# A change to a kernel

A Trainium2 kernel in raw Bass. Each change is traced through the code before it is run; then its result is given, and at the end why.

## The inputs

From the reference program:

~~~python
kernel_name = 'mk_sandwich_d2_jaxref_r8_96af5b'
~~~

The reference program's inputs, by name, type and shape:

~~~text
L0_attn_hidden_states: float32 [2, 512, 512]
L0_attn_in_proj_w: float32 [10304, 512]
L0_attn_conv_weight: float32 [6144, 4]
L0_attn_conv_bias: float32 [6144]
L0_attn_dt_bias: float32 [64]
L0_attn_A_log: float32 [64]
L0_attn_D: float32 [64]
L0_attn_norm_weight: float32 [4096]
L0_attn_out_proj_w: float32 [512, 4096]
L0_ffn_gate_t: int32 [1792, 512]
L0_ffn_up_t: int32 [1792, 512]
L0_ffn_down_t: int32 [512, 1792]
L0_ffn_gate_s: float32 [1792]
L0_ffn_up_s: float32 [1792]
L0_ffn_down_s: float32 [512]
L1_attn_Wq: float32 [512, 512]
L1_attn_bq: float32 [512]
L1_attn_Wk: float32 [512, 512]
L1_attn_bk: float32 [512]
L1_attn_Wv: float32 [512, 512]
L1_attn_bv: float32 [512]
L1_attn_Wo: float32 [512, 512]
L1_attn_bo: float32 [512]
L1_ffn_gate_w: float32 [512, 8]
L1_ffn_expert_w: float32 [8, 512, 512]
~~~

## The kernel

This version passes the check below. Parts that the changes do not touch are left out, as marked.

~~~python
import numpy as np
import concourse.bass as bass
from concourse import mybir
from concourse.alu_op_type import AluOpType as ALU
from contextlib import ExitStack
F32 = mybir.dt.float32
F32R = mybir.dt.float32r
BF16 = mybir.dt.bfloat16
I32 = mybir.dt.int32
U32 = mybir.dt.uint32
ACT = mybir.ActivationFunctionType
AX = mybir.AxisListType.X
P = 128
DM = 512
KT = DM // P
NB, L = 2, 512
NT = NB * L // P
CH = L // P
EPS = 1e-5
H, HP, NS, G, KC = 64, 64, 128, 8, 4
HG = H // G
GI = HG * HP
CT = GI // P + 2
# ... lines 24 to 27 left out
AH, HD = 32, 16
AT = DM // P
# ... lines 30 to 39 left out
        self.sem, self.n = sem, 0
# ... lines 41 to 44 left out
def program(nc, hidden, w_conv, w_gate, w_dt, conv_w, conv_b, dt_bias, A_log, Dskip, norm_w, w_out,
            ff_gu, ff_dn, gate_s, up_s, down_s, wq, wk, bqk, wv, bv, wo, bo, gate_w, expert_w, out):
    ctx = ExitStack()
    with ctx:
        def sb(name, shape, dt=F32, stack=ctx):
            return stack.enter_context(nc.sbuf_tensor(name, shape, dt))
        def sem(name):
            return ctx.enter_context(nc.semaphore(name))
        banks = ctx.enter_context(nc.psum_tensor("banks", [P, 8, 512], F32))
        def bk(i):
            return banks[:, i, :]
# ... lines 56 to 68 left out
        ident = sb("ident", [P, P])
        ones = sb("ones", [P, P])
        upto = sb("upto", [P, P])
        after = sb("after", [P, P], F32R)
# ... lines 73 to 128 left out
        dn = sf("dn", [P, 2, DM], F32R)
# ... lines 130 to 132 left out
        dsb = sf("dsb", [P, DM])
        fth = sf("fth", [P, 2, L])
        fh = sf("fh", [P, 2, L])
        hidf = sf("hidf", [P, 2, L])
        hidh = sf("hidh", [P, 2, NB * L], F32R)
        hidl = sf("hidl", [P, 2, NB * L], F32R)
        B.close()
        C = ExitStack()
        def sc(name, shape, dt=F32):
            return sb(name, shape, dt, C)
        v = sc("v", [P, NT, AH * VW + HD])
# ... lines 144 to 150 stand in the diff
        awr = prob[:, :, :, :].rearrange("p a b l -> p (a b) l")
        identb = sc("identb", [P, P], BF16)
        future = sc("future", [P, P], BF16)
        kz = sc("kz", [P, 2, 2, 2, L], F32R)
        aqr = sc("aqr", [P, 2, KT, P])
        aqh = sc("aqh", [P, 2, KT, P], F32R)
# ... lines 157 to 171 stand in the diff
        rw = sc("rw", [P, KT, NE])
        which = sc("which", [P, NE])
        tilesat = sc("tilesat", [P, NE])
        earlier = sc("earlier", [P, NE, NE])
# ... lines 176 to 242 left out
        gate_ps, up_ps, f_tanh, f_part, hid_ready, down_ps, down_added = (sem(s) for s in ("gate_ps", "up_ps", "f_tanh", "f_part", "hid_ready", "down_ps", "down_added"))
        aq_in, awr_in, v_ps, v_f, sel_ready = (sem(s) for s in (
# ... lines 245 to 252 stand in the diff
        r_dve, r_act = (sem(s) for s in ("r_dve", "r_act"))
        lg_ps, ch_ready, rank_ps, place_ready, list_ps, list_ready = (sem(s) for s in (
# ... lines 255 to 265 left out
        xnd = nc.dram_tensor("xnd", (NB * L, DM), F32).ap()
        yd = nc.dram_tensor("yd", (PAIRS + SLOT_TILES * P, DM), F32).ap()
# ... lines 268 to 281 left out
        def norm_wait(eng, q, what, n):
            eng.wait_ge(nsem[what], NT * (q - 1 if what in ("var0", "rstd0", "out", "x") else q) + n)
# ... lines 284 to 295 left out
        def products(o, terms, first=True, last=True):
# ... lines 297 to 327 left out
        def conv_made(g, s, last):
            return NB * CT * g + CT + sum(len(conv_tiles(r, last)) for r in range(s))
        def entered(g, i):
            return (CH - 1) * NB * g + (CH - 1) * (i // CH)
        QUADS = AT * NB * 2
        UNITS = 8 * QUADS
# ... lines 334 to 342 left out
        def heads_of(quad):
            t, b, u = quad // 4, quad // 2 % 2, quad % 2
# ... lines 345 to 357 stand in the diff
        POOL_LOWS, DVE_LOWS = (2, 3, 4, 5, 6), (0, 1)
        def expert_high(e):
            n = E_ORDER.index(e)
            nc.scalar.wait_ge(ew_in[n % 4], 16 * (n // 4) + 16)
            for k in range(KT):
                nc.scalar.copy(ewh[:, e, k, :], eraw[e][:, k, :]).then_inc(e_hi, 1)
# ... lines 364 to 371 stand in the diff
            with eng.Fori(1, G - 1) as g:
                for s in range(NT):
                    step(g, s, False, False)
            for s in range(NT + 2):
                step(G - 1, s, False, True)
        def heads(row):
            return cur[:, row, :].unsqueeze(2).to_broadcast([P, HG, HP])
        @block.sync
        def _(sp):
# ... lines 381 to 404 left out
            with sp.Fori(0, G - 1) as g:
# ... lines 406 to 408 left out
                sp.dma_start(conv_stage(1), w_conv[bass.ds(g + 1, 1)]).then_inc(wc_in, 16)
# ... lines 410 to 412 left out
                sp.dma_start(gate_stage, w_gate[bass.ds(g + 1, 1)]).then_inc(wg_in, 16)
                grown_load(g, 5)
                sp.wait_ge(wg_lo, KT * g + 2 * KT)
                sp.dma_start(out_stage, w_out[bass.ds(g + 1, 1)]).then_inc(wo_in, 16)
# ... lines 417 to 435 left out
            if STAGES >= 2:
# ... lines 437 to 439 left out
                with sp.Fori(0, FP - 1) as f:
                    sp.wait_ge(gu_cast, KT * f + KT)
                    sp.dma_start(gur[:, :, :, :, :], ff_gu[bass.ds(f + 1, 1)]).then_inc(gu_in, 16)
                    sp.wait_ge(dn_cast, 2 * f + 2)
                    sp.dma_start(dnr[:, :, :], ff_dn[bass.ds(f + 1, 1)]).then_inc(dn_in, 16)
            if STAGES >= 3:
                sp.dma_start(awr, wv).then_inc(awr_in, 16)
                sp.dma_start(aqr[:, 0, :, :], wq[0]).then_inc(aq_in, 16)
                sp.dma_start(aqr[:, 1, :, :], wk[0]).then_inc(aq_in, 16)
                sp.dma_start(abqk[:, :, :], bqk).then_inc(small_in, 16)
                sp.dma_start(abv[:, :], bv.partition_broadcast(P)).then_inc(small_in, 16)
                sp.dma_start(abo[:, :], bo.partition_broadcast(P)).then_inc(wide_in, 16)
# ... lines 452 to 461 stand in the diff
                    if n >= 4:
                        sp.wait_ge(ew_in[n % 4], 16 * (n // 4))
# ... lines 464 to 470 stand in the diff
                sp.wait_ge(o_tr, QUADS)
                for e in LATE:
# ... lines 473 to 490 left out
        def norm_round(q, n):
# ... lines 492 to 503 left out
            at = d.n
            i = n - 1
            if q and 0 <= i < NT:
                norm_wait(nc.vector, q, "rstd0", i + 1)
                nc.vector.tensor_scalar(acc[:, i, :], entering(q, i), mv[:, 0, i, 0:1], rs[:, 0, i:i + 1],
                                        ALU.subtract, ALU.mult).then_inc(nsem["out"], 1)
            i = n - lag - 1
            if q < STAGES and 0 <= i < NT:
                norm_wait(nc.vector, q, "rstd1", i + 1)
                nc.vector.tensor_scalar(acc[:, i, :], x[:, i, :], mv[:, 1, i, 0:1], rs[:, 1, i:i + 1],
                                        ALU.subtract, ALU.mult).then_inc(nsem["xn"], 1)
            if moments:
                nc.vector.wait_ge(d.sem, at)
                for w, i in moments:
                    at = d.inc(nc.vector.bn_aggr(mv[:, w, i, :], stats[:, w, i, :]))
                nc.vector.wait_ge(d.sem, at)
                for w, i in moments:
                    nc.vector.tensor_scalar(ve[:, w, i:i + 1], mv[:, w, i, 1:2], EPS, None,
                                            ALU.add).then_inc(nsem[("var0", "var1")[w]], 1)
# ... lines 523 to 527 left out
        def norm_vector(q, start=0, after=None):
            lag, made = 4 if q else 2, CH if q == 1 else 0
# ... lines 530 to 539 left out
        def norm_pool(q, n):
# ... lines 541 to 544 left out
            if q and 0 <= i < NT:
                norm_wait(nc.gpsimd, q, "out", i + 1)
                nc.gpsimd.tensor_tensor(x[:, i, :], x[:, i, :], acc[:, i, :], ALU.add).then_inc(nsem["x"], 1)
# ... lines 548 to 570 left out
        def _(pool):
# ... lines 572 to 575 left out
            pool.affine_select(out=ident[:, :], in_=ones[:, :], compare_op=ALU.is_equal, fill=0.0, base=0,
                               pattern=[[-1, P]], channel_multiplier=1).then_inc(consts, 1)
            pool.affine_select(out=upto[:, :], in_=ones[:, :], compare_op=ALU.is_ge, fill=0.0, base=0,
                               pattern=[[1, P]], channel_multiplier=-1).then_inc(consts, 1)
            pool.affine_select(out=after[:, :], in_=ones[:, :], compare_op=ALU.is_gt, fill=0.0, base=0,
                               pattern=[[-1, P]], channel_multiplier=1).then_inc(consts, 1)
# ... lines 582 to 592 left out
            def step(g, s, first, last):
                if not (first and s < 2):
# ... lines 595 to 598 left out
                    pool.tensor_tensor(ysq[:, 0, :], ysq[:, 0, :], ysq[:, 1, :], ALU.add).then_inc(sum_ready, 1)
# ... lines 600 to 612 left out
                if s >= 1 and 1 <= c < CH - 1:
                    pool.wait_ge(yo_ready, entered(g, i) + c)
                    pool.tensor_tensor(pair(state[:, :]), pair(state[:, :]), heads(2 * NT + i),
                                       ALU.mult).then_inc(sdec_ready, 1)
                if s == 0:
                    pool.wait_ge(cur_ready, 2 * g + 1)
                if s < NT:
# ... lines 620 to 623 left out
                    pool.tensor_tensor(pair(dtx[:, :]), tokens, heads(s), ALU.mult).then_inc(dtx_ready, 1)
                    if s % CH < CH - 1:
# ... lines 626 to 628 left out
                        pool.tensor_tensor(pair(xdec[:, :]), tokens, heads(NT + s), ALU.mult).then_inc(xdec_ready, 1)
# ... lines 630 to 655 left out
            if STAGES >= 2:
                norm_wait(pool, 1, "tr", NT)
                pool.memset(acc[:, :, :], 0.0).then_inc(consts, 1)
                if STAGES >= 3:
                    c = Count(sel_ready)
                    def made(instruction):
                        c.inc(instruction)
                        pool.wait_ge(sel_ready, c.n)
                    def counting(o, pattern, first, by_lane=0):
                        return pool.iota(o, pattern=pattern, base=first, channel_multiplier=by_lane,
                                         allow_small_or_imprecise_dtypes=True)
                    made(counting(which[:, :], [[1, NE]], 0))
                    made(counting(tilesat[:, :], [[P, NE]], 0))
                    made(counting(tileno[:, :], [[1, SLOT_TILES]], 0))
                    made(counting(tilerow[:, :], [[P, SLOT_TILES]], 0))
                    made(counting(lane[:, :], [[0, 1]], 0, 1))
                    made(counting(block1[:, :, :], [[1, NT], [NT, TOP]], 1))
                    made(counting(unused[:, :], [[P, SLOT_TILES]], PAIRS + P, 1))
                    made(counting(futf[:, :], [[1, P]], 0))
                    made(pool.tensor_copy(lanes[:, :], futf[:, :]))
                    made(pool.memset(futf[:, :], 0.0))
                    made(pool.affine_select(out=futf[:, :], in_=futf[:, :], compare_op=ALU.is_ge, fill=-1e30, base=0,
# ... lines 678 to 698 stand in the diff
                    for w in range(2):
                        pool.wait_ge(aq_hi, w + 1)
                        low(pool, aql[:, w, :, :], aqr[:, w, :, :], aqh[:, w, :, :]).then_inc(aq_lo, 1)
                for n in range(-2, ROUNDS):
# ... lines 703 to 705 left out
                    if i < NT:
                        pool.wait_ge(down_added, 4 + NT * (FP - 1) + i + 1)
                        pool.tensor_tensor(acc[:, i, :], acc[:, i, :], dsb[:, :], ALU.mult).then_inc(f_scaled, 1)
# ... lines 709 to 731 stand in the diff
                            low(pool, aql[:, w, :, :], aqr[:, w, :, :], aqh[:, w, :, :]).then_inc(aq_lo, 1)
                lows = [(e, k) for e in POOL_LOWS for k in range(KT)]
                for e, k in lows[:KT]:
                    expert_low(pool, e, k).then_inc(e_lo_pool, 1)
                for n in range(ROUNDS):
                    norm_pool(3, n)
                    expert_low(pool, *lows[n + KT]).then_inc(e_lo_pool, 1)
                for e, k in lows[KT + ROUNDS:]:
                    expert_low(pool, e, k).then_inc(e_lo_pool, 1)
                def gather(j):
                    if j >= 4:
                        pool.wait_ge(rows_in[j % 4], 16 * (j // 4))
                    pool.indirect_dma_start(xg[:, j % GATHERED, :], None, xnd[:, :], bass.IndirectOffsetOnAxis(
# ... lines 745 to 764 left out
        def _(act):
            for i in range(NT):
                norm_high(0, i)
                if i == KT - 1:
                    act.wait_ge(wdt_in, 16)
                    nc.scalar.copy(wdth, wdt).then_inc(wdt_hi, 1)
                    act.wait_ge(wc_in, 16)
                if i >= KT - 1 and i < 2 * KT - 1:
                    k = i - KT + 1
                    nc.scalar.copy(wch[:, k, :], conv_stage(0)[:, k, :]).then_inc(wc_hi, 1)
            def first_tap(n, q):
# ... lines 776 to 778 left out
                nc.scalar.activation(tap[:, q % 2, :], bk(CONV_BANKS[q % 2]), ACT.Identity,
                                     bias=parg[:, CT * KC + q:CT * KC + q + 1],
                                     scale=parg[:, KC * q + KC - 1:KC * q + KC]).then_inc(tap0, 1)
# ... lines 782 to 786 left out
            def gate_tanh(n, bank):
                act.wait_ge(gate_ready, n)
                at_least(act, gate_used, n - 1)
                nc.scalar.activation(gt, bk(bank), ACT.Tanh, scale=0.5).then_inc(tg_ready, 1)
            def weights_high(f):
                act.wait_ge(gu_in, 16 * f + 16)
                for k in range(KT):
                    nc.scalar.copy(gu[:, k, :, :, :], gur[:, k, :, :, :]).then_inc(gu_cast, 1)
            def step(g, s, first, last):
# ... lines 796 to 801 left out
                if s == 2:
# ... lines 803 to 805 left out
                    for k in range(KT):
                        nc.scalar.copy(woh[:, k, :], out_stage[:, k, :]).then_inc(wo_hi, 1)
# ... lines 808 to 837 left out
                if not (first and s < 2):
                    act.wait_ge(ss_ps, NT * g + i + 1)
                    at_least(act, rg_ready, NT * g + i - 1)
                    nc.scalar.activation(ssv[:, i % 2:i % 2 + 1], bk(4)[:, 0:1], ACT.Identity, bias=epsc[:, 0:1],
                                         scale=1.0 / GI).then_inc(ssv_ready, 1)
# ... lines 843 to 851 left out
                if not (first and s == 0) and s <= NT:
                    act.wait_ge(yn_ready, NT * g + s)
                    at_least(act, o_ready, NT * g + s - 1)
                    nc.scalar.copy(ynTh[:, :, :], kt(bk(6))).then_inc(ynT_hi, 1)
# ... lines 856 to 864 left out
            def gate_high(g):
                at_least(act, gate_ready, NT * g)
                act.wait_ge(wg_in, 16 * g + 16)
                for k in range(KT):
                    nc.scalar.copy(wgh[:, k, :], gate_stage[:, k, :]).then_inc(wg_hi, 1)
            def out_scale(g):
                act.wait_ge(wo_in, 16 * g + 16)
                for k in range(KT):
                    nc.scalar.activation(out_stage[:, k, :], out_stage[:, k, :], ACT.Copy,
                                         scale=parg[:, CT * KC + CT + k:CT * KC + CT + k + 1]).then_inc(wo_scaled, 1)
            for b in range(NB):
                act.wait_ge(dt_ps, b + 1)
                nc.scalar.copy(dtT[0:H, b, :], bk(5 + b)[0:H, :]).then_inc(dt_t, 1)
# ... lines 878 to 901 left out
            group_steps(act, step)
            for i in range(CH, NT):
                norm_high(1, i)
            if STAGES >= 2:
                def weights(t):
# ... lines 907 to 912 stand in the diff
                    act.wait_ge(dn_in, 16 * f + 16)
                    for k in range(2):
                        nc.scalar.copy(dn[:, k, :], dnr[:, k, :]).then_inc(dn_cast, 1)
                def hidden_pair(f, first, last=False):
# ... lines 917 to 920 left out
                    for q in range(4):
                        act.wait_ge(gate_ps, 4 * f + q + 1)
                        nc.scalar.activation(fth[:, q % 2, :], bk(q % 2), ACT.Tanh,
                                             scale=fscg[:, 0, q % 2:q % 2 + 1]).then_inc(f_tanh, 1)
                        if q == 2 and not last:
                            down_high(f)
                        if q % 2:
                            for r in (q - 1, q):
                                act.wait_ge(hid_f, 4 * f + r + 1)
                                nc.scalar.copy(hid_part(hidh, r), hidf[:, r % 2, :]).then_inc(hid_hi, 1)
                        if q == 1 and last:
# ... lines 932 to 934 left out
                            for k in range(KT):
                                nc.scalar.copy(awh[:, k, :], awr[:, k, :]).then_inc(aw_hi, 1)
                            weights(0)
                hidden_pair(0, True)
                with act.Fori(1, FP - 1) as f:
                    hidden_pair(f, False)
                hidden_pair(FP - 1, False, True)
            if STAGES >= 3:
                norm_scalar(2)
                act.wait_ge(v_ps, NT)
                act.wait_ge(awr_in, 32)
                for k in range(KT):
# ... lines 947 to 964 stand in the diff
                    if w >= 0:
                        quad, qi, p2 = unit(w)
# ... lines 967 to 970 left out
                        nc.scalar.copy((pA, pB)[hf][:, 2 * p2, qi % 2, 0:kw], bk(4)[:, 0:kw]).then_inc(pt_a, 1)
                    if n < UNITS:
                        quad, qi, p2 = unit(n)
# ... lines 974 to 978 left out
                            e = nc.scalar.activation(prob[:, n % 2, j, 0:kw], scores(n)[:, j, :], ACT.Exp,
                                                     bias=nmax[:, n % 2, j:j + 1])
# ... lines 981 to 991 stand in the diff
                for i in range(NT + 5):
                    if i < NT:
                        act.wait_ge(at_ps, i + 1)
                        nc.scalar.copy(attTh[:, i % 2, :], bk(i % 2)).then_inc(at_hi, 1)
                    if i == 1:
                        act.wait_ge(pv_ps, 2 * QUADS)
                        act.wait_ge(o_tr, QUADS)
# ... lines 999 to 1001 left out
                    if j >= 0:
# ... lines 1003 to 1005 left out
                        nc.scalar.copy(xnT[:, j % 2, :], bk(2 + j % 2)).then_inc(nsem["hi"], 1)
# ... lines 1007 to 1009 left out
                for j in range(SLOT_TILES + 1):
                    if j < SLOT_TILES:
# ... lines 1012 to 1014 left out
                        nc.scalar.copy(xgT[:, j % 2, 0, :], bk(j % 2)).then_inc(xg_hi, 1)
                    i = j - 1
                    if i >= 0:
# ... lines 1018 to 1020 left out
                        nc.scalar.copy(yb[:, i % 4, :], bk(2 + i % 2)).then_inc(yb_out, 1)
        @block.vector
        def _(dve):
            def taps_of(g):
                nc.vector.tensor_copy(parg[:, :], par[:, bass.ds(g, 1), :].rearrange("p a b -> p (a b)")).then_inc(par_ready, 1)
# ... lines 1026 to 1030 left out
            def convolve(n, q):
                dve.wait_ge(tap0, n + 1)
                for k in range(KC - 2, -1, -1):
# ... lines 1034 to 1036 left out
                    nc.vector.scalar_tensor_tensor(tap[:, q % 2, sh:L], bk(CONV_BANKS[q % 2])[:, 0:L - sh],
                                                   parg[:, KC * q + k:KC * q + k + 1],
                                                   tap[:, q % 2, sh:L], ALU.mult, ALU.add).then_inc(taps, 1)
            def silu(n, q, b):
                dve.wait_ge(tanh_ready, n + 1)
                nc.vector.scalar_tensor_tensor(xbc[:, q, b * L:(b + 1) * L], th[:, :], 1.0,
                                               tap[:, q % 2, :], ALU.add, ALU.mult).then_inc(xbc_ready, 1)
# ... lines 1044 to 1046 left out
            def gate_made(n, bank, b, j):
                dve.wait_ge(tg_ready, n)
                nc.vector.scalar_tensor_tensor(gate_kept(b, j), gt.rearrange("p (a t) -> p a t", a=4), 1.0,
                                               bk(bank).rearrange("p (a t) -> p a t", a=4), ALU.add, ALU.mult).then_inc(gate_used, 1)
# ... lines 1051 to 1078 left out
            for u in range(2):
                rows = slice(HP * u, HP * u + HP)
# ... lines 1081 to 1090 left out
            def step(g, s, first, last):
# ... lines 1092 to 1175 left out
                if not (first and s < 2):
                    dve.wait_ge(o_ready, NT * g + i + 1)
                    dve.wait_ge(rg_ready, NT * g + i + 1)
                    nc.vector.scalar_tensor_tensor(acc[:, i % NT, :], bk(1), rg[:, i % 2:i % 2 + 1], acc[:, i % NT, :],
                                                   ALU.mult, ALU.add).then_inc(out_added, 1)
# ... lines 1181 to 1183 left out
            if STAGES >= 2:
                dve.wait_ge(small_in, 16 * 10)
                chain(nc.vector.tensor_scalar(fsc[:, 0, :], gus[:, 0, :], 0.5, None, ALU.mult))
                nc.vector.tensor_tensor(fsc[:, 1, :], fsc[:, 0, :], gus[:, 1, :], ALU.mult).then_inc(f_part, 1)
            norm_vector(1, NT)
            if STAGES >= 2:
# ... lines 1190 to 1192 left out
                def add_down(f, b):
                    for i in range(b * CH, (b + 1) * CH):
                        dve.wait_ge(down_ps, NT * f + i + 1)
                        nc.vector.tensor_tensor(acc[:, i, :], acc[:, i, :], bk(4 + i % 4), ALU.add).then_inc(down_added, 1)
# ... lines 1197 to 1199 left out
                def hidden(f, q, first):
# ... lines 1201 to 1203 left out
                    nc.vector.scalar_tensor_tensor(fh[:, q % 2, :], fth[:, q % 2, :], 1.0, bk(q % 2), ALU.add,
                                                   ALU.mult).then_inc(f_part, 1)
                    dve.wait_ge(f_part, 4 * f + q + 2)
                    dve.wait_ge(up_ps, 4 * f + q + 1)
                    nc.vector.scalar_tensor_tensor(hidf[:, q % 2, :], fh[:, q % 2, :],
                                                   fscg[:, 1, q % 2:q % 2 + 1], bk(2 + q % 2),
                                                   ALU.mult, ALU.mult).then_inc(hid_f, 1)
# ... lines 1211 to 1213 left out
                def hidden_pair(f, first):
                    if not first:
                        dve.wait_ge(hid_ready, 4 * f)
                    nc.vector.tensor_copy(fscg[:, :, :], fsc[:, :, bass.ds(2 * f, 2)]).then_inc(fsc_ready, 1)
# ... lines 1218 to 1236 left out
                with dve.Fori(1, FP - 1) as f:
# ... lines 1238 to 1240 left out
                def values(i):
                    dve.wait_ge(v_ps, i + 1)
                    nc.vector.tensor_tensor(v[:, i, 0:AH * VW].rearrange("p (h d) -> p h d", h=AH)[:, :, 0:HD],
                                            bk(2 + i % 2).rearrange("p (h d) -> p h d", h=AH),
                                            abv[:, :].rearrange("p (h d) -> p h d", h=AH), ALU.add).then_inc(v_f, 1)
# ... lines 1246 to 1248 left out
            if STAGES >= 3:
                def lows(m, w):
# ... lines 1251 to 1265 stand in the diff
                        nc.vector.tensor_reduce(nmax[:, n % 2, :], scores(n), AX, ALU.max, negate=True).then_inc(max_ready, 1)
                    w = n - 2
                    if 0 <= w < UNITS:
                        quad, qi, p2 = unit(w)
# ... lines 1270 to 1273 left out
                        nc.vector.tensor_copy((pA, pB)[hf][:, 2 * p2 + 1, qi % 2, 0:kw], bk(5)[:, 0:kw]).then_inc(pt_v, 1)
# ... lines 1275 to 1280 left out
                    if n % 8 == O_BACK % 8 and quad >= 0:
# ... lines 1282 to 1286 left out
                        nc.vector.reciprocal(prec[:, :, :], back[:, :, :, HD]).then_inc(prec_ready, 1)
                        dve.wait_ge(prec_ready, quad + 1)
                        nc.vector.tensor_tensor(
                            att[:, b * CH:(b + 1) * CH, HD * ch:HD * (ch + 4)].rearrange("p c (h d) -> p c h d", h=4),
                            back[:, :, :, 0:HD],
# ... lines 1292 to 1302 stand in the diff
                        dve.wait_ge(at_hi, i + 1)
                        low(nc.vector, attTl[:, i % 2, :], bk(i % 2), attTh[:, i % 2, :]).then_inc(at_lo, 1)
                    if i >= 1:
                        dve.wait_ge(ao_ps, i)
                        nc.vector.tensor_tensor(acc[:, i - 1, :], bk(6 + (i - 1) % 2), abo[:, :], ALU.add).then_inc(ao_ready, 1)
# ... lines 1308 to 1312 left out
                dve.wait_ge(sel_ready, SEL)
                chain(nc.vector.tensor_tensor(earlier[:, :, :], spread(which[:, :], [NE, NE], 1), spread(which[:, :], [NE, NE], 2),
                                              ALU.is_lt))
                chain(nc.vector.tensor_scalar(earlier[:, :, :], earlier[:, :, :], float(P), None, ALU.mult))
# ... lines 1317 to 1324 left out
                flat = topf[:, :, :].rearrange("p i c -> p (i c)")
# ... lines 1326 to 1328 left out
                nc.vector.tensor_tensor(chosen[:, :, :], oh[:, :, 0, :], oh[:, :, 1, :], ALU.add).then_inc(ch_ready, 1)
                dve.wait_ge(ch_ready, 1)
                nc.vector.tensor_reduce(number[:, :], chosen[:, :, :].rearrange("p i e -> p e i"), AX, ALU.add).then_inc(ch_ready, 1)
# ... lines 1332 to 1357 left out
                nc.vector.tensor_scalar(expert_of[:, 0:SLOT_TILES], lt[:, 0, :], -1.0, None, ALU.add).then_inc(list_ready, 1)
# ... lines 1359 to 1362 left out
                nc.vector.tensor_scalar(row_from[:, :], lti[:, :], NB * L - 1, None, ALU.bitwise_and).then_inc(list_ready, 1)
# ... lines 1364 to 1366 left out
                nc.vector.tensor_scalar(row_to[:, :], lt[:, 2, :], float(-P), None, ALU.add).then_inc(list_ready, 1)
# ... lines 1368 to 1370 left out
            if STAGES >= 4:
                nc.vector.tensor_tensor(rt[:, 0, :], lg8[:, :, 1], lg8[:, :, 0], ALU.subtract).then_inc(r_dve, 1)
                for j in range(SLOT_TILES):
                    dve.wait_ge(xg_hi, j + 1)
                    low(nc.vector, xgT[:, j % 2, 1, :], bk(j % 2), xgT[:, j % 2, 0, :]).then_inc(xg_lo, 1)
                    if j == 0:
                        dve.wait_ge(r_act, 1)
                        nc.vector.tensor_scalar(rt[:, 3, :], rt[:, 1, :], 1.0, None, ALU.add).then_inc(r_dve, 1)
# ... lines 1379 to 1381 left out
                        nc.vector.tensor_tensor(rt[:, 3, :], rt[:, 2, :], rt[:, 1, :], ALU.mult).then_inc(r_dve, 1)
# ... lines 1383 to 1394 left out
        def _(pe):
            mat = nc.tensor.matmul
# ... lines 1397 to 1419 left out
            def step(g, s, first, last):
# ... lines 1421 to 1526 left out
            for n, mask in enumerate((after[:, :].bitcast(F32), ones[:, :])):
                mat(bk(3 + n), mask, per[:, 0:NT, :].rearrange("p c h -> p (c h)"), start=True, stop=True).then_inc(dt_cum, 1)
# ... lines 1529 to 1587 left out
            if STAGES >= 3:
                def values(i):
# ... lines 1590 to 1592 left out
                    tok = slice(i * P, (i + 1) * P)
# ... lines 1594 to 1599 left out
                        norm_turn(2, i)
                    if i >= 2:
                        values(i - 2)
# ... lines 1603 to 1634 stand in the diff
                    pe.wait_ge(pt_v, 8 * quad + 4 * hf + 4)
                    if hf == 0 and quad:
                        pe.wait_ge(att_ready, quad)
                    probs = (pA, pB)[hf]
                    for c in range(2 * hf + 2):
                        lo = max(c - 2 * hf, 0)
                        for h in range(4):
                            rows = slice(32 * h, 32 * h + 32)
                            m = mat(bk(6)[rows, (2 * hf + lo) * P:(2 * hf + 2) * P].rearrange("p (c q) -> p c q", q=P),
                                    v[:, b * CH + c, VW * (ch + h):VW * (ch + h) + 32],
                                    probs[:, h, lo:2, c * P:(c + 1) * P], start=(c == 0), stop=(c == 2 * hf + 1))
# ... lines 1646 to 1664 stand in the diff
                            o, many = scores(n)[:, heads[0]:heads[1], :], heads[1] - heads[0]
                            mat(o, qs[:, quad % 2, p2, qi * P:kw], kz[:, quad % 2, p2, heads[0]:heads[1], 0:kw], start=True, stop=False)
                            m = mat(o[:, :, kw - P:kw], identb[:, :], future[:, :].unsqueeze(1).to_broadcast([P, many, P]),
                                    start=False, stop=True)
                        m.then_inc(s_ready, 1)
                    w = n - 2
                    if 0 <= w < UNITS:
                        pe.wait_ge(exp_ready, w + 1)
                        for j in range(2):
                            if w:
                                pe.wait_ge((pt_a, pt_v)[j], w)
                            for c in range(unit(w)[1] + 1):
                                m = pe.transpose(bk(4 + j)[:, c * P:(c + 1) * P], prob[:, w % 2, j, c * P:(c + 1) * P], ident[:, :])
                            m.then_inc(pt_ps, 1)
                    quad = n // 8
                    if n % 8 == A_AHEAD and quad < QUADS:
# ... lines 1681 to 1684 left out
                    if n % 8 == O_BACK % 8 and quad >= 0:
                        pe.wait_ge(o_out, quad + 1)
                        for c in range(CH):
                            m = pe.transpose(bk(6)[:, c * P:(c + 1) * P], osb[:, c * P:(c + 1) * P], ident[:, :])
# ... lines 1689 to 1695 stand in the diff
                            pe.wait_ge(att_ready, QUADS)
                        if i >= 2:
                            pe.wait_ge(at_lo, i - 1)
                        for k in range(KT):
                            m = pe.transpose(bk(i % 2)[:, k * P:(k + 1) * P], att[:, i, k * P:(k + 1) * P], ident[:, :])
                        m.then_inc(at_ps, 1)
                    if 1 <= i <= NT:
# ... lines 1703 to 1707 left out
                        cols = [slice(k * P, (k + 1) * P) for k in range(KT)]
                        products(bk(6 + j % 2), [(attTh[:, j % 2, c], attTl[:, j % 2, c], awh[:, k, :], awl[:, k, :])
                                                 for k, c in enumerate(cols)]).then_inc(ao_ps, 1)
# ... lines 1711 to 1729 left out
                mat(bk(6)[:, 0:NE], ones[:, :], number[:, :], start=True, stop=True).then_inc(rank_ps, 1)
# ... lines 1731 to 1772 left out
def kernel(**inputs):
# ... lines 1774 to 1776 left out
    def rows(w):
# ... lines 1778 to 1822 left out
~~~

## The check

Each version is built for the chip and then run in the instruction-level simulator with its race detector on. The run must end, and the outputs must be finite and agree with the reference within bounds. A version can fail by a data race, a semaphore race, a deadlock, NaN or inf, wrong values, a read of memory that it has not written, or a refusal by the build. The simulator fills memory that was never written with NaN and refuses most reads of bytes that still belong to an earlier tile.

## Change 1, to the kernel above

~~~diff
--- before.py
+++ after.py
@@ -144,7 +144,7 @@
         pA = sc("pA", [P, 4, 2, 2 * P])
         pB = sc("pB", [P, 4, 2, L])
         osb = sc("osb", [P, L])
-        kst = sc("kst", [P, 2, L], F32R)
+        under_qs = sc("under_qs", [P, 2, L])
         qs = sc("qs", [P, 2, 2, L], F32R)
         att = acc
         prob = sc("prob", [P, 2, 2, L])
@@ -157,15 +157,12 @@
         aql = sc("aql", [P, 2, KT, P], F32R)
         qh = sc("qh", [P, 2, L], F32R)
         ql = sc("ql", [P, 2, L], F32R)
-        selz = sc("selz", [P, 4, 4, P], F32R)
         abv = sc("abv", [P, DM])
         futf = sc("futf", [P, P])
-        fold = sc("fold", [P, 2, HD])
-        spare = sc("spare", [P, 352 + 4 * DM])
+        spare = sc("spare", [P, 384 + 8 * DM])
         awh = sc("awh", [P, KT, DM], F32R)
         awl = sc("awl", [P, KT, DM], F32R)
         abo = sc("abo", [P, DM])
-        head = sc("head", [P, 2])
         nmax = sc("nmax", [P, 2, 2])
         prec = sc("prec", [P, CH, 4])
         abqk = sc("abqk", [P, 2, AT])
@@ -245,8 +242,8 @@
             "aq_in", "awr_in", "v_ps", "v_f", "sel_ready"))
         aw_hi, aw_lo, aq_hi, aq_lo = (sem(s) for s in ("aw_hi", "aw_lo", "aq_hi", "aq_lo"))
         wide_in = sem("wide_in")
-        qk_ps, qk_h, qk_l, st_ps, st_k, st_q, kpad = (sem(s) for s in (
-            "qk_ps", "qk_h", "qk_l", "st_ps", "st_k", "st_q", "kpad"))
+        qk_ps, qk_h, qk_l, q_scaled = (sem(s) for s in ("qk_ps", "qk_h", "qk_l", "q_scaled"))
+        qk_in = [sem(f"qk_in{n}") for n in range(2)]
         s_ready, max_ready, exp_ready, pt_ps, pt_a, pt_v, pv_ps, o_out, o_tr, prec_ready, att_ready = (sem(s) for s in (
             "s_ready", "max_ready", "exp_ready", "pt_ps", "pt_a", "pt_v", "pv_ps", "o_out", "o_tr", "prec_ready", "att_ready"))
         at_ps, at_hi, at_lo, ao_ps, ao_ready = (sem(s) for s in ("at_ps", "at_hi", "at_lo", "ao_ps", "ao_ready"))
@@ -345,13 +342,9 @@
             return b, t * HT + 4 * u
         def pieces(n):
             m, s = n // 16, n % 16
-            for at, what in ((0, ("k", 0, 1)), (1, ("k", 1, 1)), (2, ("q", 0, 1)), (3, ("q", 1, 1))):
-                if s == at:
-                    return (m,) + what
-            for at, what in ((5, ("proj", 0, 0)), (6, ("proj", 0, 1)), (8, ("proj", 1, 0)), (9, ("proj", 1, 1)),
-                             (11, ("k", 0, 0)), (12, ("k", 1, 0)), (13, ("q", 0, 0)), (14, ("q", 1, 0))):
-                if s == at and m + 1 < AT * NB:
-                    return (m + 1,) + what
+            for w, at in ((0, (3, 4, 5, 6)), (1, (8, 9, 10, 11))):
+                if s in at and m + 1 < AT * NB:
+                    return m + 1, w, at.index(s)
             return None
         EARLY, LATE = (2, 3, 4, 5, 6), (0, 1)
         E_ORDER = EARLY + LATE + (NE - 1,)
@@ -364,8 +357,10 @@
         def expert_low(eng, e, k):
             eng.wait_ge(e_hi, KT * E_ORDER.index(e) + k + 1)
             return low(eng, ewl[:, e, k, :], eraw[e][:, k, :], ewh[:, e, k, :])
-        ORDER = (("k", 0), ("k", 1), ("q", 0), ("q", 1))
-        SEL = 9 + 8 + 2 + 4 * 8
+        SEL = 9 + 4 + 1
+        STACK = 2 * (3 + 3 * 2)
+        def stacked(quad):
+            return 16 * STACK * (quad // 2 + 1)
         def group_steps(eng, step):
             for s in range(NT):
                 step(0, s, True, False)
@@ -452,10 +447,29 @@
                 sp.dma_start(rw[:, :, :], gate_w).then_inc(wide_in, 16)
                 sp.wait_ge(aw_lo, KT)
                 sp.dma_start(awr, wo).then_inc(awr_in, 16)
-                with sp.Fori(0, AT - 1) as t:
-                    sp.wait_ge(aq_lo, 2 * t + 2)
-                    sp.dma_start(aqr[:, 0, :, :], wq[bass.ds(t + 1, 1)]).then_inc(aq_in, 16)
-                    sp.dma_start(aqr[:, 1, :, :], wk[bass.ds(t + 1, 1)]).then_inc(aq_in, 16)
+                for m in range(AT * NB):
+                    for u in range(2):
+                        quad = 2 * m + u
+                        if quad >= 2:
+                            sp.wait_ge(s_ready, 8 * (quad - 1))
+                        for w in range(2):
+                            sp.wait_ge(qk_l, 2 * m + w + 1)
+                            for p2 in range(2):
+                                of = 32 * (2 * u + p2)
+                                for r, part in enumerate((qh, ql, qh) if w == 0 else (qh, qh, ql)):
+                                    if w == 0:
+                                        sp.dma_start(qs[32 * r:32 * r + 32, quad % 2, p2, :].bitcast(F32), part[of:of + 32, w, :].bitcast(F32)
+                                                     ).then_inc(qk_in[quad % 2], 16)
+                                    else:
+                                        for j in range(2):
+                                            row, at = of + HD * j, 32 * r + HD * j
+                                            sp.dma_start(kz[at:at + HD, quad % 2, p2, j, :].bitcast(F32), part[row:row + HD, w, :].bitcast(F32)
+                                                         ).then_inc(qk_in[quad % 2], 16)
+                    t = m // NB
+                    if m % NB == 0 and t + 1 < AT:
+                        sp.wait_ge(aq_lo, 2 * t + 2)
+                        sp.dma_start(aqr[:, 0, :, :], wq[t + 1]).then_inc(aq_in, 16)
+                        sp.dma_start(aqr[:, 1, :, :], wk[t + 1]).then_inc(aq_in, 16)
             if STAGES >= 4:
                 def load_expert(e):
                     n = E_ORDER.index(e)
@@ -464,7 +478,8 @@
                     sp.dma_start(eraw[e][:, :, :], expert_w[e]).then_inc(ew_in[n % 4], 16)
                 sp.wait_ge(qk_ps, 2 * AT * NB)
                 sp.wait_ge(v_f, NT)
-                sp.wait_ge(st_ps, 4 * QUADS)
+                for n in range(2):
+                    sp.wait_ge(qk_in[n], stacked(QUADS - 2 + n))
                 for e in EARLY:
                     load_expert(e)
                 sp.wait_ge(o_out, QUADS)
@@ -678,21 +693,7 @@
                                             pattern=[[-1, P]], channel_multiplier=1))
                     made(pool.tensor_copy(future[:, :], futf[:, :]))
                     made(pool.tensor_copy(identb[:, :], ident[:, :]))
-                    flat = fold[:, :, :].rearrange("p a b -> p (a b)")
-                    made(pool.tensor_tensor(flat, ident[:, 0:32], ident[:, 32:64], ALU.add))
-                    made(pool.tensor_tensor(flat, flat, ident[:, 64:96], ALU.add))
-                    made(pool.tensor_tensor(flat, flat, ident[:, 96:128], ALU.add))
-                    made(pool.memset(selz[:, :, :, :].bitcast(F32), 0.0))
-                    for pr in range(4):
-                        rows = slice(32 * pr, 32 * pr + 32)
-                        for m, reps in enumerate(((0, 2), (1, 3), (0, 1), (2, 3))):
-                            dst = selz[rows, pr, m, :].rearrange("p (a r d) -> p a r d", a=2, r=4)
-                            for r in reps:
-                                made(pool.tensor_scalar(dst[:, :, r, :], fold[rows, :, :], HD ** -0.5 if m < 2 else 1.0,
-                                                        None, ALU.mult))
-                    for j, (base, step) in enumerate(((63, -1), (-64, 1))):
-                        made(pool.affine_select(out=head[:, j:j + 1], in_=ones[:, 0:1], compare_op=ALU.is_ge, fill=0.0,
-                                                base=base, pattern=[[0, 1]], channel_multiplier=step))
+                    made(pool.memset(kz[:, :, :, :, :].bitcast(F32), 0.0))
                     for k in range(KT):
                         pool.wait_ge(aw_hi, k + 1)
                         low(pool, awl[:, k, :], awr[:, k, :], awh[:, k, :]).then_inc(aw_lo, 1)
@@ -709,23 +710,13 @@
             if STAGES >= 3:
                 pool.memset(v[:, :, AH * VW:], 0.0).then_inc(sel_ready, 1)
                 pool.memset(v[:, :, 0:AH * VW].rearrange("p n (h d) -> p n h d", h=AH)[:, :, :, HD:], 1.0).then_inc(sel_ready, 1)
+                pool.wait_ge(sel_ready, SEL + 2)
+                pool.memset(qs[3 * 32:P, :, :, :].bitcast(F32), 0.0).then_inc(sel_ready, 1)
+                pool.wait_ge(sel_ready, SEL + 3)
                 for k in range(KT):
                     pool.wait_ge(aw_hi, KT + k + 1)
                     low(pool, awl[:, k, :], awr[:, k, :], awh[:, k, :]).then_inc(aw_lo, 1)
-                def padded(quad, p2):
-                    pool.wait_ge(st_k, 2 * quad + p2 + 1)
-                    if quad >= 2:
-                        pool.wait_ge(s_ready, 8 * (quad - 1))
-                    for j in range(2):
-                        m = pool.tensor_scalar(kz[:, quad % 2, p2, j, :], kst[:, p2, :].bitcast(F32), head[:, j:j + 1],
-                                               None, ALU.mult)
-                    m.then_inc(kpad, 1)
-                for p2 in range(2):
-                    padded(0, p2)
                 for n in range(UNITS):
-                    piece = pieces(n)
-                    if piece and piece[1] == "k":
-                        padded(2 * piece[0] + piece[3], piece[2])
                     if n % 32 == 14 and n // 32 + 1 < AT:
                         for w in range(2):
                             pool.wait_ge(aq_hi, 2 * (n // 32 + 1) + w + 1)
@@ -907,6 +898,8 @@
                     if t:
                         act.wait_ge(qk_ps, 4 * t)
                     act.wait_ge(aq_in, 32 * t + 32)
+                    nc.scalar.activation(aqr[:, 0, :, :], aqr[:, 0, :, :], ACT.Copy, scale=HD ** -0.5).then_inc(q_scaled, 1)
+                    act.wait_ge(q_scaled, t + 1 + (t > 0))
                     for w in range(2):
                         nc.scalar.copy(aqh[:, w, :, :], aqr[:, w, :, :]).then_inc(aq_hi, 1)
                 def down_high(f):
@@ -947,18 +940,16 @@
                     nc.scalar.copy(awh[:, k, :], awr[:, k, :]).then_inc(aw_hi, 1)
                 def high(m, w):
                     act.wait_ge(qk_ps, 2 * m + w + 1)
+                    if m:
+                        for u in range(2):
+                            act.wait_ge(qk_in[u], stacked(2 * (m - 1) + u))
                     nc.scalar.activation(qh[:, w, :], bk(7), ACT.Identity,
                                          bias=abqk[:, w, m // NB:m // NB + 1]).then_inc(qk_h, 1)
-                def queries(quad, p2):
-                    act.wait_ge(st_ps, 4 * quad + 2 + p2 + 1)
-                    if quad >= 2:
-                        act.wait_ge(s_ready, 8 * (quad - 1))
-                    nc.scalar.copy(qs[:, quad % 2, p2, :], bk(7)).then_inc(st_q, 1)
                 act.wait_ge(small_in, 16 * 12)
+                nc.scalar.activation(abqk[:, 0, :], abqk[:, 0, :], ACT.Copy, scale=HD ** -0.5).then_inc(q_scaled, 1)
+                act.wait_ge(q_scaled, 2)
                 for w in range(2):
                     high(0, w)
-                for p2 in range(2):
-                    queries(0, p2)
                 act.wait_ge(aw_lo, 2 * KT)
                 for n in range(UNITS + 2):
                     w = n - 2
@@ -981,11 +972,9 @@
                         e.then_inc(exp_ready, 1)
                         piece = pieces(n)
                         if piece:
-                            m, what, i, u = piece
-                            if what == "proj" and u == 1:
-                                high(m, i)
-                            if what == "q":
-                                queries(2 * m + u, i)
+                            m, w, part = piece
+                            if part == KT - 1:
+                                high(m, w)
                         if n % 32 == 14 and n // 32 + 1 < AT:
                             weights(n // 32 + 1)
                 highs = EARLY + LATE
@@ -1251,15 +1240,8 @@
                     dve.wait_ge(qk_h, 2 * m + w + 1)
                     nc.vector.scalar_tensor_tensor(ql[:, w, :], bk(7), abqk[:, w, m // NB:m // NB + 1],
                                                    qh[:, w, :].bitcast(F32), ALU.add, ALU.subtract).then_inc(qk_l, 1)
-                def keys(quad, p2):
-                    dve.wait_ge(st_ps, 4 * quad + p2 + 1)
-                    if quad >= 1:
-                        dve.wait_ge(kpad, 2 * quad - 1 + p2)
-                    nc.vector.tensor_copy(kst[:, p2, :], bk(7)).then_inc(st_k, 1)
                 for w in range(2):
                     lows(0, w)
-                for p2 in range(2):
-                    keys(0, p2)
                 for n in range(UNITS + O_BACK - 7):
                     if n < UNITS:
                         dve.wait_ge(s_ready, n + 1)
@@ -1292,11 +1274,9 @@
                             prec[:, :, :].unsqueeze(3).to_broadcast([P, CH, 4, HD]), ALU.mult).then_inc(att_ready, 1)
                     piece = pieces(n) if n < UNITS else None
                     if piece:
-                        m, what, i, u = piece
-                        if what == "proj" and u == 1:
-                            lows(m, i)
-                        if what == "k":
-                            keys(2 * m + u, i)
+                        m, w, part = piece
+                        if part == KT - 1:
+                            lows(m, w)
                 dve.wait_ge(wide_in, 32)
                 for i in range(NT + 1):
                     if i < NT:
@@ -1603,32 +1583,15 @@
                 def project(m, w, part):
                     b = m % NB
                     if part == 0:
-                        if w:
-                            pe.wait_ge(qk_l, 2 * m + 1)
-                        elif m:
-                            pe.wait_ge(st_q, 4 * m)
+                        if m or w:
+                            pe.wait_ge(qk_l, 2 * m + w)
                         if w == 0 and b == 0:
                             pe.wait_ge(aq_lo, 2 * (m // NB) + 2)
                     tok = slice(b * L, (b + 1) * L)
                     o = products(bk(7), [(aqh[:, w, k, :], aql[:, w, k, :], xTh[:, k, tok], xTl[:, k, tok])
-                                         for k in (2 * part, 2 * part + 1)], first=part == 0, last=part == 1)
-                    if part == 1:
+                                         for k in (part,)], first=part == 0, last=part == KT - 1)
+                    if part == KT - 1:
                         o.then_inc(qk_ps, 1)
-                def stack(m, what, p2, u):
-                    n, w, pr = ORDER.index((what, p2)), "qk".index(what), 2 * u + p2
-                    if n == 0:
-                        pe.wait_ge(qk_l, 2 * m + 2) if u == 0 else pe.wait_ge(st_q, 4 * m + 2)
-                    elif n < 3:
-                        pe.wait_ge(st_k, 4 * m + 2 * u + n)
-                    else:
-                        pe.wait_ge(st_q, 4 * m + 2 * u + 1)
-                    mat(bk(7), selz[:, pr, 2 * w, :], qh[:, w, :], start=True, stop=False)
-                    mat(bk(7), selz[:, pr, 2 * w + 1, :], ql[:, w, :], start=False, stop=True).then_inc(st_ps, 1)
-                def prepare(m, what, i, u):
-                    if what == "proj":
-                        project(m, i, u)
-                    else:
-                        stack(m, what, i, u)
                 def weighted(quad, hf):
                     b, ch = heads_of(quad)
                     pe.wait_ge(pt_a, 8 * quad + 4 * hf + 4)
@@ -1646,19 +1609,16 @@
                     m.then_inc(pv_ps, 1)
                 pe.wait_ge(sel_ready, SEL)
                 for w in range(2):
-                    for part in range(2):
+                    for part in range(KT):
                         project(0, w, part)
-                for what, i in ORDER:
-                    stack(0, what, i, 0)
                 pe.wait_ge(v_f, NT)
-                pe.wait_ge(sel_ready, SEL + 2)
+                pe.wait_ge(sel_ready, SEL + 3)
                 for n in range(UNITS + O_BACK - 7):
                     if n < UNITS:
                         quad, qi, p2 = unit(n)
                         kw = (qi + 1) * P
                         if n % 8 == 0:
-                            pe.wait_ge(kpad, 2 * quad + 2)
-                            pe.wait_ge(st_q, 2 * quad + 2)
+                            pe.wait_ge(qk_in[quad % 2], stacked(quad))
                         if n >= 2:
                             pe.wait_ge(exp_ready, n - 1)
                         for heads in ((0, 2),) if qi < 2 else ((0, 1), (1, 2)):
@@ -1689,7 +1649,7 @@
                         m.then_inc(o_tr, 1)
                     piece = pieces(n) if n < UNITS else None
                     if piece:
-                        prepare(*piece)
+                        project(*piece)
                 for i in range(NT + 6):
                     if i < NT:
                         if i == 0:
~~~

### Trace

1. The diff, in order.
- Tiles: `kst` becomes the same-sized `under_qs`. `selz`, `fold` and `head` go, and `spare` grows.
- Semaphores: `st_*` and `kpad` go. `q_scaled` and `qk_in[0..1]` arrive.
- `pieces` schedules four single-k projection parts per operand. `SEL` becomes 14, with `STACK` and `stacked` new.
- SP: DMAs copy `qh`/`ql` into `qs`/`kz`, `aqr` loads are interleaved, and the wait before the experts changes.
- Pool: selector building and `padded` go. Memsets of `kz` and of `qs` partitions 96-127 arrive.
- ACT: `aqr[:,0]` and `abqk[:,0]` are scaled, `high` waits on `qk_in`, and `queries` goes.
- DVE: `keys` goes.
- PE: `project` uses one k per part, `stack` goes, and scores wait on `qk_in` and `SEL + 3`.

2. Does the layout shift? `kst` was 2*512*4 = 4096 B, and so is `under_qs`, so `qs`, `prob`, `kz`, `aqr` through `ql` stay put. Removed before `awh`: `selz` 8192 and `fold` 128, in all 8320. `spare` grows from 352+2048 to 384+4096 words, 2080 words = 8320 B. So `awh` stays, and `abv` and `futf` slide down into bytes that `selz` held. Only the 8-byte `head` disappears after that. No space growth.

3. Is the `SEL` count right? Iotas `which, tilesat, tileno, tilerow, lane, block1, unused, futf` give 8; `lanes` 9; memset `futf` 10; affine_select 11; `future` 12; `identb` 13; `kz` memset 14. `9 + 4 + 1` = 14. The two `v` memsets reach 16 and the `qs` memset 17 = `SEL + 3`, which PE awaits before scoring.

4. Does the early `kz` memset hit bytes the feed-forward part still uses? C reuses B's space. `kz` lies between `future`, which Pool writes at this same point, and `aqr`, which SP fills after only the FFN loads. B is a run of allocations from below, with its top at `hidl`. The tile declarations of B are partly left out, so its end cannot be summed. Nothing printed puts a live B tile between those early-written neighbours. The risk stays small but open. The `qs` memset comes after `down_added` of the last slice, beside the `v` memsets, when PE has finished its FFN reads.

5. DMA counts. Per quad: 2 `p2` times (3 for q + 3*2 for k) = 18, times 16 = 288. `stacked(0)` = 288, `stacked(1)` = 288 on the other semaphore, `stacked(15)` = 2304. Can increments of a later quad fill a wait? Quad 2 shares `qk_in[0]` with quad 0. SP waits `s_ready >= 8`, and PE reaches 8 only after passing `qk_in[0] >= 288`. ACT's first wait in `high(m, 0)` precedes `qk_l` 2m+1, which quad 2m needs. At `high(m, 1)` those values were already observed. Every wait asks for the full sum, as the Trainium skill's DMA page requires, since partial counts show nothing.

6. Data hazards of `qs`/`kz`. Quad 2 overwrites slot 0 after `s_ready >= 8`, so units 0-7 have finished reading. Quad 15 waits 112, so quads through 13 are done. The zero memset of `kz` precedes the DMAs: PE waits `SEL`, projects, then `qk_ps`, `qk_h`, `qk_l`, then SP. The `qs` memset covers partitions 96-127 and the DMAs cover 0-95: disjoint.

7. Hazards of `qh`/`ql`. SP waits `qk_l >= 2m+w+1`, which follows `qk_h`, so both are written. `high(1, 0)` waits 288 on both semaphores, so quads 0 and 1 have been copied. DVE rewrites `ql` only after the new `qk_h`. Ordered.

8. Is there a cycle? m=1: `high(1, 0)` at n=6 needs quads 0 and 1, which have no `s_ready` wait. `high(1, 1)` at n=11 gives `qk_l` 4, quad 2 is needed at n=16. Middle: `high(2, 0)` at n=22 needs quad 3, whose gate is `s_ready >= 16`, met after unit 15. PE reaches unit 22 since ACT completes exp before blocking. Last: `high(7, 0)` at n=102 needs quad 13, gate 96, met. No cycle.

9. `aqr` reload. After m=0, SP waits `aq_lo >= 2` and loads t=1; ACT wants `aq_in` 64 at n=14. After m=2, gate 4 was met at n=14; t=2 is wanted at n=46, while quad 5 needs only `s_ready` 32. `weights(1)` waits `qk_ps >= 4`, reached at n=11, before it overwrites `aqh`; the first part for m=2 is n=19 and waits `aq_lo >= 4`. Holds.

10. `q_scaled`: `weights(0)` makes 1 and waits 1; the bias makes 2; `weights(1)` makes 3 and waits 1+1+1 = 3. Pool reads `aqr` only after `aq_hi`, which follows that wait. DVE reads `abqk` behind `qk_h`. Both q weights and q bias take 0.25, once each.

11. Values. Stack rows give qh*kh, ql*kh, qh*kl; the dropped ql*kl is tiny. Each `kz[..., j, :]` holds only rows 32r+16j to +15, the rest zero, so heads stay apart. Partitions 96-127 are zero on both sides.

12. Bank 7. Parts 0..3 run at n%16 = 3..6 and 8..11, starting at part 0 and stopping at part 3. `project(1, 0, 0)` waits `qk_l >= 2` and `project(0, 1, 0)` waits 1, so ACT and DVE have both read the bank. DVE waits `qk_h`, so the two readers do not meet. Scores and transposes use other banks.

13. Legality. The skill's DMA page says a float32r destination always casts, and cast is SWDGE only; both sides are bitcast to F32, so the SP DMA is a plain copy. It may start at partition 16, being no engine operand. The removed selectors were memset through the same bitcast. `kz` and `qs` memsets are SBUF on Pool.

14. Expert loads: SP awaits 2304 on both semaphores, `qk_ps` 16 and `v_f`, so `qh`, `ql`, `abv` and `aqr` are free. The overlay declarations are left out, though the unchanged end of `spare` fits them.

15. Weighing: the riskiest new access is the early `kz` memset, supported only by its early-written neighbours; the DMA stacking is closed by `qk_in[quad % 2]` and `s_ready`. The forecast is a pass, with a data race or a stale-space fault as the residual.

Verdict before the run: it passes the check (chance of passing: 77 in 100).

### Result

The version passed the check. It also gave the right result on a Trainium2 chip.

## Why change 1 passed

A near version failed with a data race:

~~~text
RaceCondition: Serialization hazard (Pool instruction with Q7 core 6 writing SBUF partitions 96-111 then Pool instruction with Q7 core 0 writing SBUF partitions 96-111): the earlier instruction is Pool instruction #645 and engine Pool is only synchronized with Pool instructions through #642 when the current instruction issues; two Q7 cores both reading, or both writing, the same 16 SBUF partitions at the same time can corrupt data and hang the Pool engine (seen on trn2 hardware). Make the Pool engine wait for the earlier instruction's completion before it issues the current one.
Earlier instruction:
[cut]
~~~

From that version to this one:

~~~diff
--- before.py
+++ after.py
@@ -711,5 +711,7 @@
                 pool.memset(v[:, :, AH * VW:], 0.0).then_inc(sel_ready, 1)
                 pool.memset(v[:, :, 0:AH * VW].rearrange("p n (h d) -> p n h d", h=AH)[:, :, :, HD:], 1.0).then_inc(sel_ready, 1)
+                pool.wait_ge(sel_ready, SEL + 2)
                 pool.memset(qs[3 * 32:P, :, :, :].bitcast(F32), 0.0).then_inc(sel_ready, 1)
+                pool.wait_ge(sel_ready, SEL + 3)
                 for k in range(KT):
                     pool.wait_ge(aw_hi, KT + k + 1)
~~~

The new Pool write `pool.memset(qs[3 * 32:P, :, :, :].bitcast(F32), 0.0)` is where this could most easily have broken. For a Pool compute instruction, Q7 cores are counted from the operand's start partition (settled fact). Starting at 96, core 0 takes partitions 96-111 and core 1 takes 112-127. The two `v` memsets just before start at partition 0, so there core 6 owns 96-111. Queue order does not separate the cores: the Trainium skill's GPSIMD page says consecutive Pool instructions are no barrier between them.

`pool.wait_ge(sel_ready, SEL + 2)` holds the `qs` memset until both `v` memsets have completed. `pool.wait_ge(sel_ready, SEL + 3)` does the same in the other direction, before `low(pool, awl[:, k, :], ...)`, which starts at partition 0.

The near version lacks exactly these two waits. Its message reports core 6, then core 0, writing 96-111, with Pool synchronized only through #642 when #645 was the earlier instruction. That order fits a `v` memset, likely the second, followed by the `qs` memset. Disjoint tiles do not help, because the message's rule concerns the partitions, not the bytes. The reverse pair, which the second wait guards, is not reported in the printed part of the message.

The trace in hindsight. The forecast was right, but no step reached the line that decides it. Step 3 counts `SEL + 3` = 17 correctly, and only as PE's gate. Step 6 calls the `qs` memset and the DMAs disjoint, and step 13 closes with "`kz` and `qs` memsets are SBUF on Pool". Neither compares start partition 96 with the neighbours at 0, nor cites Pool's two waits. Step 15 named the early `kz` memset instead as riskiest. The recounts hold: 8320 B, 288, 2304, 112, 102.

Steps 4 and 14 rested on left-out overlay declarations, and step 12's "Scores" on the left-out `scores`. The pass settles these for the simulator, and the correct chip result agrees.

To carry over. When a change adds a Pool compute instruction whose operand starts at a partition other than 0, recount which Q7 core serves each 16 partitions, and look for a completion wait between it and its Pool neighbours on both sides, even when their tiles are disjoint.
